# A change to a kernel

A Trainium2 kernel in raw Bass. Each change is traced through the code before it is run; then its result is given, and at the end why.

## The inputs

From the reference program:

~~~python
kernel_name = 'mk_adaln_ffn_d2_seqx_r8_7c649d'
~~~

The reference program's inputs, by name, type and shape:

~~~text
x: float32 [64, 32, 512]
cond_512: float32 [64, 64]
L0_cond_weights: float32 [4, 32, 32, 3]
L0_cond_biases: float32 [4, 32]
L0_cond_mod_w: float32 [4, 32, 64]
L0_cond_mod_b: float32 [4, 32]
L0_ffn_gate_w: float32 [16, 512]
L0_ffn_bias: float32 [16]
L0_ffn_Wg: float32 [16, 256, 512]
L0_ffn_Wu: float32 [16, 256, 512]
L0_ffn_Wd: float32 [16, 512, 256]
L0_ffn_Sg: float32 [256, 512]
L0_ffn_Su: float32 [256, 512]
L0_ffn_Sd: float32 [512, 256]
L1_cond_weights: float32 [4, 32, 32, 3]
L1_cond_biases: float32 [4, 32]
L1_cond_mod_w: float32 [4, 32, 64]
L1_cond_mod_b: float32 [4, 32]
L1_ffn_W_base: float32 [512, 512]
L1_ffn_b_base: float32 [512]
L1_ffn_W_gate: float32 [8, 512]
L1_ffn_A: float32 [8, 16, 512]
L1_ffn_B: float32 [8, 512, 16]
~~~

## The kernel

This version passes the check below. Parts that the changes do not touch are left out, as marked.

~~~python
import numpy as np
from contextlib import ExitStack
import concourse.bass as bass
import concourse.mybir as mybir
P = 128
B, C, L = 64, 32, 512
SPG = P // C
NG = B * C // P
STYLE, LAYERS, TAPS = 64, 4, 3
NTAP = 18
HC = L // P
E0, TOP0, I0 = 16, 4, 256
IC = I0 // P
E1, R1, TOP1 = 8, 16, 2
GU = 2 * I0
PACK = HC * (L + E1 + E1 * R1) + L
# ... lines 17 to 23 stand in the diff
EPS = 1e-8
BLUR = 0.125
C_ID, C_TRI, C_ONE = 0, P, 2 * P
C_E = 3 * P
# ... lines 28 to 34 stand in the diff
    ADD, SUB, MUL = ALU.add, ALU.subtract, ALU.mult
    ds = bass.ds
    ctx = ExitStack()
    with ctx:
        top = [nc.sbuf_base]
        def at(name, shape, dt, offset=None):
            size = int(np.prod(shape[1:])) * 4
            if offset is None:
                offset = (top[0] + 31) // 32 * 32
                top[0] = offset + size
            return nc.alloc_sbuf_tensor_at(name, shape, dt, offset=offset), offset
        def new(name, shape, dt=F):
            return at(name, shape, dt)[0]
# ... lines 48 to 50 left out
        in3, in3_at = at("in3", [P, 2, 2, 2, PADDED], R)
        in4, in4_at = at("in4", [P, 2, 2, 2, PADDED], R)
        SLOT = 2 * PACK
        in34_end = top[0]
        pack, pack_at = at("pack", [P, 3, 2, PACK], R, (in34_end - SLOT * 4) // 32 * 32)
        assert pack_at >= in3_at
        top[0] = pack_at + 3 * SLOT * 4
        rawp, rawp_at = at("rawp", [P, 2, PACK], F)
# ... lines 59 to 73 stand in the diff
        styl = new("styl", [STYLE, B])
        mod_s = new("mod_s", [P, 2, LAYERS, NG])
        dem = new("dem", [P, 2, LAYERS, NG])
        dtmp = new("dtmp", [P, 2, LAYERS, NG])
        scl = new("scl", [P, 2, LAYERS, NG])
        bia = new("bia", [P, 2, LAYERS, NG])
        edge = new("edge", [P, 2, NG])
        gateF = new("gateF", [P, HC, E0])
        gateT = new("gateT", [P, 2, HC, E0], R)
        gbias = new("gbias", [P, E0])
        tg = new("tg", [P, 2, E0])
        sc = new("sc", [P, 2, E0])
# ... lines 86 to 92 stand in the diff
        tabf = new("tabf", [1, 3, TILES])
        tab = new("tab", [1, 3, TILES], I)
        idx = new("idx", [P, 2, TOP0], I)
# ... lines 96 to 102 stand in the diff
        for c in range(2):
            t_, o_ = at(f"craw{c}", [P, 15, P], F, o); craw.append(t_); o += 15 * P * 4
            t_, o_ = at(f"cf{c}", [P, NTAP, P], F, o); cf.append(t_); o += NTAP * P * 4
            t_, o_ = at(f"cu{c}", [P, 2, 2, TAPS, P], F, o); cu.append(t_); o += 12 * P * 4
# ... lines 107 to 137 stand in the diff
        def hold(eng, semaphore, count):
            eng.wait_ge(semaphore, count)
            eng.nop(nofuse=True)
        def sem(name):
            return ctx.enter_context(nc.semaphore(name))
# ... lines 143 to 151 left out
        s_scales = sem("scales_ready")
        s_taps = [sem(f"taps_ready{c}") for c in range(2)]
        s_pads = sem("pads_zeroed")
# ... lines 155 to 157 left out
        s_split = [sem(f"split_done{c}") for c in range(2)]
        s_conv = [sem(f"conv_bank{c}") for c in range(2)]
# ... lines 160 to 162 left out
        s_xtl = [sem(f"xt_low{c}") for c in range(2)]
        s_gate = [sem(f"gate_sums{c}") for c in range(2)]
        s_tanh = sem("gate_tanh")
        s_score = sem("score_steps")
# ... lines 167 to 177 stand in the diff
        s_pk = sem("pack_ready")
        s_tx = [sem(f"tile_in{u}") for u in range(2)]
        s_txt = sem("tile_xt")
        s_txh = sem("tile_xt_high")
# ... lines 182 to 189 left out
        s_ty = sem("tile_y")
        s_tys = [sem(f"tile_saved{u}") for u in range(2)]
# ... lines 192 to 206 left out
        NB = NG // 2
        BANKS = 12
        CREDIT = 2
        def body_loop(eng, body, first=0):
            with eng.Fori(first, NB - 1) as i:
                body(i, False)
            body(NB - 1, True)
# ... lines 214 to 224 left out
        def _(sp):
            sp.dma_start(con[:, :], a["consts"]).then_inc(s_const, 16)
# ... lines 227 to 232 left out
            sp.dma_start(gbias[:, :], a["gate_bias"]).then_inc(s_const, 16)
            sp.dma_start(bb[:, :], a["base_bias"]).then_inc(s_const, 16)
            for g in range(2):
                sp.dma_start(xrow[:, g, :], a["x"][g]).then_inc(s_x[0][g], 16)
            for u in range(2):
                sp.sem_inc(s_saved[u], 16)
            def chain0(i, last):
                if not last:
                    for u in range(2):
                        sp.wait_ge(s_val[0], BANKS * i + 1 + u)
                        sp.dma_start(xrow[:, u, :], a["x"][ds(2 * i + 2 + u, 1), :, :].rearrange("a p l -> p (a l)"))\
                          .then_inc(s_x[0][u], 16)
                for u in range(2):
                    sp.wait_ge(s_crow[0], 2 * i + u + 1)
                    sp.dma_start(xtok[ds((2 * i + u) * P, P), :], crow[:, u, :]).then_inc(s_saved[u], 16)
            body_loop(sp, chain0)
            for u in range(2):
                sp.wait_ge(s_saved[u], 16 * (NB + 1))
            def load(h, u, src, row, free=True):
                if free:
                    sp.wait_ge(s_txt, 2 * h + u - 1)
                sp.dma_start(tin[:, u, :], src[ds(row, P), :]).then_inc(s_tx[u], 16)
            for u in range(2):
                load(0, u, xtok, u * P, free=False)
            with sp.Fori(0, NG // 2 - 1) as i:
# ... lines 258 to 266 stand in the diff
                for u in range(2):
                    load(NG // 2 + i + 1, u, xs, block_of(2 * i + 2 + u))
            for u in range(2):
                sp.wait_ge(s_tys[u], 16 * ((NG + TILES) // 2 + 1))
            sp.wait_ge(s_pk, NPACK)
            def load1(g, u):
                sp.dma_start(xrow[:, u, :], a["x"][ds(g, 1), :, :].rearrange("a p l -> p (a l)"))\
                  .then_inc(s_x[1][u], 16)
                sp.dma_start(gath[:, u, TOP0, :], ytok[ds(g * P, P), :]).then_inc(s_gsh[u], 16)
            def keep_x1(g, u):
                sp.wait_ge(s_comb, g + 1)
                sp.dma_start(x1d[ds(g * P, P), :], xrow[:, u, :]).then_inc(s_x1s[u], 16)
# ... lines 279 to 282 left out
            for u in range(2):
                sp.sem_inc(s_out[u], 16)
            def residual(i):
                for u in range(2):
                    hold(sp, s_x1s[u], 16 * i + 16)
                    sp.wait_ge(s_fin, 2 * i + u + 1)
                    sp.dma_start(res[:, u, :], x1d[ds((2 * i + u) * P, P), :]).then_inc(s_res[u], 16)
            def store_out(i):
                for u in range(2):
                    sp.wait_ge(s_fin, 2 * i + u + 1 + CREDIT)
                    sp.dma_start(out[ds((2 * i + u) * P, P), :], yo[:, u, :]).then_inc(s_out[u], 16)
            def next_in(i):
                for u in range(2):
                    hold(sp, s_x1s[u], 16 * i + 16)
                    sp.wait_ge(s_val[1], BANKS * i + 1 + u)
# ... lines 298 to 308 left out
            for u in range(2):
                sp.wait_ge(s_out[u], 16 * (NB + 1))
        def chain_scalar(act, c):
            def body(i, last, late):
                k = 0
                for layer, u, h in ([(0, 0, 0), (0, 1, 0)] + [(1, u, h) for u in range(2) for h in range(2)]
# ... lines 315 to 318 left out
                    act.wait_ge(s_split[c], BANKS * i + k)
# ... lines 320 to 331 left out
                if not last:
                    for u in range(2):
                        k += 1
                        act.wait_ge(s_split[c], BANKS * i + k)
# ... lines 336 to 360 left out
        def split(dve, c, n, slot_, dst):
# ... lines 362 to 364 left out
            dve.tensor_tensor(dst(1), val[:, slot_, :], dst(0).bitcast(F), SUB).then_inc(s_split[c], 1)
# ... lines 366 to 393 left out
        def products(pe, dst, terms, start=True, stop=True):
            n = len(terms) * len(PARTS)
            k = 0
            for lhs, rhs in terms:
                for p, q in PARTS:
                    mm = pe.matmul(dst, lhs(p), rhs(q), start=start and k == 0, stop=stop and k == n - 1)
                    k += 1
            return mm
        def chain_tensor(pe, c):
            def tap(n):
                return lambda p: taps[c][:, p, n, :]
            def body(i, last, late):
                for u in range(2):
                    pe.wait_ge(s_split[c], BANKS * i + 1 + u)
                    products(pe, bank[BANK_OF[0][u][0]][:, :],
                             [(tap(k), lambda p, u=u, k=k: in1[:, u, p, k:k + L]) for k in range(TAPS)])\
                        .then_inc(s_conv[c], 1)
                    late(1 + u)
                for u in range(2):
                    pe.wait_ge(s_split[c], BANKS * i + 3 + u)
                    for h in range(2):
                        products(pe, bank[BANK_OF[1][u][h]][:, :],
                                 [(tap(3 + 4 - 2 * k + h), lambda p, u=u, k=k: in2[:, u, p, k:k + L])
                                  for k in range(TAPS)]).then_inc(s_conv[c], 1)
                    late(4 + 2 * u)
                for u in range(2):
                    pe.wait_ge(s_split[c], BANKS * i + 6 + 2 * u)
                    for h, where in ((0, ((1, 0), (0, 1), (1, 1))), (1, ((0, 1), (1, 1), (0, 2)))):
                        products(pe, bank[BANK_OF[2][u][h]][:, :],
                                 [(tap(9 + k), lambda p, u=u, s=s, q=q: in3[:, u, s, p, q:q + L])
                                  for k, (s, q) in enumerate(where)]).then_inc(s_conv[c], 1)
                    late(8 + 2 * u)
                for u in range(2):
                    pe.wait_ge(s_split[c], BANKS * i + 10 + 2 * u)
                    products(pe, bank[BANK_OF[3][u][0]][:, :],
                             [(tap(12 + r), lambda p, u=u, r=r: in4[:, u, r % 2, p, r // 2:r // 2 + L])
                              for r in range(6)]).then_inc(s_conv[c], 1)
                    late(11 + u)
# ... lines 432 to 438 stand in the diff
                    mm = pe.transpose(bank[6 + u][:, j * P:(j + 1) * P], crow[:, u, j * P:(j + 1) * P], ident)
                mm.then_inc(s_xt[c], 1)
        def XT(u):
            return [(lambda p, j=j: xT[:, u, p, j, :]) for j in range(HC)]
        @block.scalar
        def _(act):
            act.wait_ge(s_dvar, 1)
            act.activation(dtmp[:, :, :, :], dem[:, :, :, :], ACT.Sqrt).then_inc(s_root, 1)
            act.wait_ge(s_scales, 1)
            def late0(i):
                def late(k):
                    if k == 2:
                        chain_xt_high(act, 0, i)
                    if k == 6:
                        for u in range(2):
                            act.wait_ge(s_gate[0], 2 * i + u + 1)
                            act.activation(tg[:, u, :], bank[6 + u][:, 0:E0], ACT.Tanh, scale=0.5)\
                               .then_inc(s_tanh, 1)
# ... lines 457 to 460 left out
            act.sem_inc(s_ty, CREDIT)
# ... lines 462 to 469 left out
            def silu(h, u):
                act.wait_ge(s_tup, 2 * h + u + 1)
                act.activation(sg[:, u, :], bank[u][:, 0:I0], ACT.Silu).then_inc(s_tsg, 1)
            def rows(h, u):
                act.wait_ge(s_tdn, 2 * h + u + 1)
                act.wait_ge(s_tys[u], 16 * h + 16)
                act.activation(ty[:, u, :], bank[4 + u][:, :], ACT.Copy).then_inc(s_ty, 1)
            for u in range(2):
                act.sem_inc(s_tys[u], 16)
            def save(h, u, dst, k):
                hold(act, s_ty, 2 * h + u + 1 + CREDIT)
                act.dma_start(dst[ds(k * P, P), :], ty[:, u, :]).then_inc(s_tys[u], 16)
            def tiles(h0, n, dst):
                xt_high(h0, 0)
                xt_high(h0, 1)
                silu(h0, 0)
                with act.Fori(0, n - 1) as i:
                    h = h0 + i
                    xt_high(h + 1, 0)
                    zt_high(h, 0)
                    silu(h, 1)
                    rows(h, 0)
                    xt_high(h + 1, 1)
                    save(h, 0, dst, 2 * i)
                    zt_high(h, 1)
                    silu(h + 1, 0)
                    rows(h, 1)
                    save(h, 1, dst, 2 * i + 1)
                h = h0 + n - 1
                zt_high(h, 0)
                silu(h, 1)
                rows(h, 0)
                save(h, 0, dst, 2 * n - 2)
                zt_high(h, 1)
                rows(h, 1)
                save(h, 1, dst, 2 * n - 1)
            tiles(0, NG // 2, ytok)
            tiles(NG // 2, TILES // 2, ys)
            def late1(i):
                def late(k):
                    if k == 2:
                        chain_xt_high(act, 1, i)
                    if k == 6:
                        for u in range(2):
                            act.wait_ge(s_lmax, 2 * i + u + 1)
                            act.activation(lg[:, u, 8:16], bank[6 + u][:, 0:E1], ACT.Exp, bias=lg[:, u, 1:2],
                                           accum_out=lg[:, u, 2:3]).then_inc(s_exp, 1)
                    if k == 10:
                        for u in range(2):
                            act.wait_ge(s_ht, 2 * i + u + 1)
                            act.activation(hwT[:, u, 0, :], bank[6 + u][:, HT:HT + P], ACT.Copy).then_inc(s_hth, 1)
# ... lines 521 to 524 left out
        def _(pe):
            pe.wait_ge(s_setup_in[0], 48)
            sview = styl[:, :].rearrange("k (g b) -> k b g", b=SPG)
            for c in range(2):
                for layer in range(LAYERS):
                    for b in range(SPG):
                        mm = pe.matmul(bank[0][:, (c * LAYERS + layer) * NG:(c * LAYERS + layer + 1) * NG],
                                       modT[:, c, layer, b, :], sview[:, b, :], start=b == 0, stop=b == SPG - 1)
            mm.then_inc(s_sty, 1)
            pe.wait_ge(s_sq, 1)
            for c in range(2):
                for layer in range(LAYERS):
                    n = (c * LAYERS + layer) * NG
                    mm = pe.matmul(bank[1][:, n:n + NG], csq[c][:, layer, :], dtmp[:, c, layer, :],
                                   start=True, stop=True)
            mm.then_inc(s_dsum, 1)
            pe.wait_ge(s_taps[0], 1)
            pe.wait_ge(s_pads, 1)
            pe.wait_ge(s_const, 64)
            def late0(i):
                def late(k):
                    if k == 2:
                        chain_turn(pe, 0, i)
                    if k == 4:
                        for u in range(2):
                            pe.wait_ge(s_xtl[0], 2 * i + u + 1)
# ... lines 551 to 563 stand in the diff
                mm.then_inc(s_txt, 1)
            def up(h, u, package, half):
                ready, where = package
                if half == 0:
                    hold(pe, s_pk, ready)
                    pe.wait_ge(s_txl, 2 * h + u + 1)
                js = range(HC // 2) if half == 0 else range(HC // 2, HC)
                mm = products(pe, bank[u][:, :],
                              [(XT(u)[j], lambda p, j=j: where(p, j * GU)) for j in js],
                              start=half == 0, stop=half == 1)
                if half == 1:
                    mm.then_inc(s_tup, 1)
            def turn_z(h, u):
                pe.wait_ge(s_tz, 2 * h + u + 1)
                for j in range(IC):
                    mm = pe.transpose(bank[2 + u][:, j * P:(j + 1) * P], z[:, u, j * P:(j + 1) * P], ident)
                mm.then_inc(s_tzt, 1)
# ... lines 581 to 587 left out
            def tiles(h0, n, package):
                turn(h0, 0)
                turn(h0, 1)
                w0 = package(0)
                up(h0, 0, w0, 0)
                up(h0, 0, w0, 1)
                with pe.Fori(0, n - 1) as i:
                    h = h0 + i
                    turn(h + 1, 0)
                    w1 = package(2 * i + 1)
                    up(h, 1, w1, 0)
                    turn_z(h, 0)
                    w0 = package(2 * i)
                    up(h, 1, w1, 1)
                    down(h, 0, w0)
                    turn(h + 1, 1)
                    w2 = package(2 * i + 2)
                    up(h + 1, 0, w2, 0)
                    turn_z(h, 1)
                    up(h + 1, 0, w2, 1)
                    down(h, 1, w1)
                h = h0 + n - 1
                w0, w1 = package(2 * n - 2), package(2 * n - 1)
                up(h, 1, w1, 0)
                turn_z(h, 0)
                up(h, 1, w1, 1)
                down(h, 0, w0)
                turn_z(h, 1)
                down(h, 1, w1)
            tiles(0, NG // 2, lambda k: (1, lambda p, n: pack[:, place(0), p, n:n + 512]))
            pe.wait_ge(s_route, 1)
# ... lines 619 to 625 left out
            pe.wait_ge(s_pads, 2)
# ... lines 627 to 677 left out
        def _(dve):
            count = [0]
            def link(ins):
                count[0] += 1
                ins.then_inc(s_chain, 1)
                dve.wait_ge(s_chain, count[0])
            tt, ts = dve.tensor_tensor, dve.tensor_scalar
# ... lines 685 to 693 left out
            for c in range(2):
                dve.wait_ge(s_setup_in[1 + c], 16)
                w, q = craw[c], csq[c]
                for lay, src in ((0, 0), (1, 12), (2, 6), (3, 9)):
                    for k in range(3):
                        ins = dve.scalar_tensor_tensor(out=q[:, 3 * lay + k, :], in0=w[:, src + k, :],
# ... lines 700 to 709 left out
            for c in range(2):
                for lay in range(LAYERS):
                    n = (c * LAYERS + lay) * NG
                    ins = ts(mod_s[:, c, lay, :], bank[0][:, n:n + NG], vec[:, c, 0, lay:lay + 1], None, ADD)
            link(ins)
            tt(dtmp[:, :, :, :], mod_s[:, :, :, :], mod_s[:, :, :, :], MUL).then_inc(s_sq, 1)
            dsum = dem[:, :, :, :].rearrange("p c l g -> p (c l g)")
            dve.wait_ge(s_dsum, 1)
            ts(dsum, bank[1][:, 0:2 * LAYERS * NG], EPS, None, ADD).then_inc(s_dvar, 1)
# ... lines 719 to 727 left out
            for c in range(2):
                into = [mod_s[:, c, 0, :], dem[:, c, 1, :], mod_s[:, c, 2, :], mod_s[:, c, 3, :]]
                outof = [dem[:, c, 0, :], mod_s[:, c, 1, :], dem[:, c, 2, :], dem[:, c, 3, :]]
                for lay in range(LAYERS - 1):
                    tt(scl[:, c, lay, :], outof[lay], into[lay + 1], MUL)
                    link(ts(bia[:, c, lay, :], into[lay + 1], vec[:, c, 1, lay:lay + 1],
                            2.0 if lay == 1 else 1.0, MUL, MUL))
                dve.tensor_copy(scl[:, c, 3, :], outof[3])
                link(ts(edge[:, c, :], bia[:, c, 1, :], 1.75 / 2.0, None, MUL))
            dve.wait_ge(s_const, 64)
# ... lines 738 to 839 stand in the diff
                   xT[:, u, 0, :, :].rearrange("p c t -> p (c t)").bitcast(F), SUB).then_inc(s_txl, 1)
            def zt_low(h, u):
                dve.wait_ge(s_tzh, 2 * h + u + 1)
                tt(zT[:, u, 1, :, :].rearrange("p c t -> p (c t)"), bank[2 + u][:, 0:I0],
                   zT[:, u, 0, :, :].rearrange("p c t -> p (c t)").bitcast(F), SUB).then_inc(s_tzl, 1)
# ... lines 845 to 873 stand in the diff
                g = 2 * h + u
                dve.wait_ge(s_x[1][u], 16 * h + 16)
                dve.wait_ge(s_gsh[u], 16 * h + 16)
                step(tt(xrow[:, u, :], xrow[:, u, :], gath[:, u, TOP0, :], ADD))
                dve.wait_ge(s_gat[u], 16 * TOP0 * (h + 1))
                for k in range(TOP0):
                    ins = dve.scalar_tensor_tensor(out=xrow[:, u, :], in0=gath[:, u, k, :],
# ... lines 881 to 884 left out
                ins.then_inc(s_comb, 1)
# ... lines 886 to 888 left out
            def body1(i, last, late):
                k = 0
                def step(ins):
                    nonlocal k
                    k += 1
                    ins.then_inc(s_chain, 1)
                    hold(dve, s_chain, start1 + 2 * TOP0 * i + k)
# ... lines 896 to 899 left out
            def late1(i):
                n = 0
                def step(ins):
                    nonlocal n
                    n += 1
                    ins.then_inc(s_low, 1)
                    hold(dve, s_low, LOW_STEPS * i + n)
                def largest(u):
                    dve.wait_ge(s_gate[1], 2 * i + u + 1)
                    step(dve.tensor_reduce(lg[:, u, 0:1], bank[6 + u][:, 0:E1], AX.X, ALU.max))
                    ts(lg[:, u, 1:2], lg[:, u, 0:1], -1.0, None, MUL).then_inc(s_lmax, 1)
# ... lines 911 to 939 left out
                def result(u):
# ... lines 941 to 944 left out
                    tt(yo[:, u, :], yo[:, u, :], res[:, u, :], ADD).then_inc(s_fin, 1)
# ... lines 946 to 957 left out
        def _(pool):
            count = [0]
            def link(ins):
                count[0] += 1
                ins.then_inc(s_pchain, 1)
                pool.wait_ge(s_pchain, count[0])
# ... lines 964 to 971 left out
            def load_pack(h, b):
                pool.dma_start(raws[b], whole(3 * h + b)).then_inc(s_raw[b], 16)
            def high_pack(h, b):
                pool.dma_start(pack[:, place(b), 0, :], whole(3 * h + b)).then_inc(s_pk_hi[b], 16)
            def split_pack(h, b):
                hold(pool, s_raw[b], 16 * h + 16)
                hold(pool, s_pk_hi[b], 16 * h + 16)
                pool.tensor_tensor(pack[:, place(b), 1, :], raws[b], pack[:, place(b), 0, :].bitcast(F), SUB)\
                    .then_inc(s_pk, 1)
                pool.wait_ge(s_pk, 3 * h + b + 1)
            pool.wait_ge(s_val[0], 1)
            for b in (0, 2):
                load_pack(0, b)
# ... lines 985 to 1008 stand in the diff
                    hold(pool, s_pool_in[u], 16 * i + 16)
# ... lines 1010 to 1020 stand in the diff
                high_pack(h, b)
                split_pack(h, b)
                if more:
                    load_pack(h + 1, b)
            with pool.Fori(0, NPACK // 3 - 2) as j:
                for b in range(3):
                    package(j + 1, b, True)
            for b in range(3):
# ... lines 1029 to 1036 stand in the diff
                    pool.indirect_dma_start(out=gath[:, u, k, :], out_offset=None, in_=ys,
                                            in_offset=bass.IndirectOffsetOnAxis(ap=idx[:, u, k:k + 1], axis=0))\
                        .then_inc(s_gat[u], 16)
            for u in range(2):
                gather(u, u)
            with pool.Fori(0, NB - 1) as i:
# ... lines 1043 to 1045 left out
def laid_out(x, cond_512, w):
    f = np.float32
    arr = {}
    arr["x"] = np.ascontiguousarray(x).reshape(NG, P, L)
    con = np.zeros((P, C_END), f)
    con[:, C_ID:C_ID + P] = np.eye(P)
    con[:, C_TRI:C_TRI + P] = np.triu(np.ones((P, P)), 1)
    con[:, C_ONE:C_ONE + P] = 1
    con[:, C_E:C_E + E0] = np.arange(E0)
# ... lines 1055 to 1060 stand in the diff
    vec = np.zeros((P, 2, 2, LAYERS), f)
    for c in range(2):
        mw, mb = w[f"L{c}_cond_mod_w"], w[f"L{c}_cond_mod_b"]
        for b in range(SPG):
# ... lines 1065 to 1107 left out
~~~

## The check

Each version is built for the chip and then run in the instruction-level simulator with its race detector on. The run must end, and the outputs must be finite and agree with the reference within bounds. A version can fail by a data race, a semaphore race, a deadlock, NaN or inf, wrong values, a read of memory that it has not written, or a refusal by the build. The simulator fills memory that was never written with NaN and refuses most reads of bytes that still belong to an earlier tile.

## Change 1, to the kernel above

~~~diff
--- before.py
+++ after.py
@@ -17,7 +17,8 @@
 DOWN = HC * GU
 NPACK = 1 + E0 + 1
 TILES = NG * TOP0 + E0
-SPARE = TILES * P
+CAP = NG * P
+SPARE = E0 * CAP
 ROWS = SPARE + E0 * P
 PADDED = L + 2
 CONV_SCALE = 1.0 / float(np.sqrt(C * TAPS ** 2))
@@ -28,7 +29,8 @@
 C_T = C_E + E0
 C_P = C_T + TILES
 C_SP = C_P + 1
-C_END = C_SP + E0
+C_FIRST = C_SP + E0
+C_END = C_FIRST + E0
 def build(nc, a, out):
     F, R, I, U = mybir.dt.float32, mybir.dt.float32r, mybir.dt.int32, mybir.dt.uint32
     ALU, ACT, AX = mybir.AluOpType, mybir.ActivationFunctionType, mybir.AxisListType
@@ -59,15 +61,15 @@
         raw1, _ = at("raw1", [P, PACK], F, in1_at)
         assert in1_at + PACK * 4 <= in3_at
         raws = [rawp[:, 0, :], raw1[:, :], rawp[:, 1, :]]
-        val = new("val", [P, 2, L])
-        xrow = new("xrow", [P, 2, L])
-        crow = new("crow", [P, 2, L])
+        val, val_at = at("val", [P, 2, L], F)
+        xrow, xrow_at = at("xrow", [P, 2, L], F)
+        crow, crow_at = at("crow", [P, 2, L], F)
         xT = new("xT", [P, 2, 2, HC, P], R)
         tin, tin_at = at("tin", [P, 2, L], F)
         sg = new("sg", [P, 2, I0])
         z, z_at = at("z", [P, 2, I0], F)
         zT, zT_at = at("zT", [P, 2, 2, IC, P], R)
-        ty, ty_at = at("ty", [P, 2, L], F)
+        ty = at("ty", [P, 2, L], F, crow_at)[0]
         con = new("con", [P, C_END])
         ident = con[:, C_ID:C_ID + P]
         vec = new("vec", [P, 2, 2, LAYERS])
@@ -86,7 +88,21 @@
         m8 = new("m8", [P, 2, 8])
         i8 = new("i8", [P, 2, 8], U)
         topv = new("topv", [P, NG, 8])
-        topi = new("topi", [P, NG, 8])
+        topi = new("topi", [P, NG, TOP0])
+        slots_f = new("slots_f", [P, NG, TOP0])
+        moved = new("moved", [P, NG, TOP0])
+        yslot = new("yslot", [P, NG, TOP0], I)
+        itop = new("itop", [P, 2, 8])
+        hot = new("hot", [P, 2, TOP0, E0])
+        picked = new("picked", [P, 2, E0])
+        before = new("before", [P, E0])
+        rank = new("rank", [P, 2, E0])
+        slotf = new("slotf", [P, 2, TOP0])
+        prow, prow_at = at("prow", [P, 2, L], F)
+        counts = new("counts", [P, E0])
+        plan = new("plan", [P, 10, E0])
+        plani = new("plani", [P, 2, E0], I)
+        wsum = new("wsum", [P, NG])
         wtok = new("wtok", [P, NG, TOP0])
         slot = new("slot", [P, NG, TOP0], I)
         padi = new("padi", [P, E0], I)
@@ -96,7 +112,7 @@
         bb = new("bb", [P, L])
         lg = new("lg", [P, 2, 64])
         i8b = new("i8b", [P, 2, 8], U)
-        zero = new("zero", [P, L])
+        nil = new("nil", [P, 1])
         warm = new("warm", [P, 2])
         o = in34_end
         craw, cf, cu, csq = [], [], [], []
@@ -107,31 +123,22 @@
             t_, o_ = at(f"csq{c}", [P, 12, P], F, o); csq.append(t_); o += 12 * P * 4
         assert o <= rawp_at + 2 * PACK * 4, (o, rawp_at + 2 * PACK * 4)
         modT, _ = at("modT", [STYLE, 2, LAYERS, SPG, P], F, in3_at)
-        o = in3_at
-        GE = [P, NG, E0]
-        oh = []
-        for k in range(TOP0):
-            oh.append(at(f"oh{k}", GE, F, o)[0]); o += NG * E0 * 4
-        rt = []
-        for k in range(9):
-            rt.append(at(f"rt{k}", GE, F, o)[0]); o += NG * E0 * 4
-        small = [at(f"rs{k}", [P, E0], F, o + k * E0 * 4)[0] for k in range(12)]
-        smalli = [at(f"rsi{k}", [P, E0], I, o + (12 + k) * E0 * 4)[0] for k in range(4)]
-        o += 16 * E0 * 4
-        assert o <= in3_at + 2 * 2 * 2 * PADDED * 4
-        cmp_t = at("cmp_t", [1, TILES, E0], F, in4_at)[0]
         res = at("res", [P, 2, L], F, tin_at)[0]
         hw = at("hw", [P, 2, P], F, z_at)[0]
         hwT = at("hwT", [P, 2, 2, P], R, zT_at)[0]
-        yo = at("yo", [P, 2, L], F, ty_at)[0]
+        yo = at("yo", [P, 2, L], F, prow_at)[0]
+        hot_all = at("hot_all", [P, NG, TOP0, E0], F, val_at)[0]
+        zero = at("zero", [P, L], F, xrow_at + L * 4)[0]
+        cmp_t = at("cmp_t", [1, TILES, E0], F, val_at)[0]
         gath = at("gath", [P, 2, TOP0 + 1, L], F, rawp_at)[0]
         assert top[0] <= nc.sbuf_usable_end, (top[0], nc.sbuf_usable_end)
         bank = [ctx.enter_context(nc.psum_tensor(f"bank{k}", [P, 512], F)) for k in range(8)]
         xtok = nc.dram_tensor("token_x", (NG * P, L), F).ap()
         ytok = nc.dram_tensor("token_y", (NG * P, L), F).ap()
         xs = nc.dram_tensor("sorted_x", (ROWS, L), F).ap()
-        ys = nc.dram_tensor("sorted_y", (TILES * P, L), F).ap()
+        ys = nc.dram_tensor("tile_y", (TILES * P, L), F).ap()
         x1d = nc.dram_tensor("x1_rows", (NG * P, L), F).ap()
+        RANK = P
         HT = 2 * P
         def place(package):
             return (package + 2) % 3
@@ -167,11 +174,17 @@
         s_low = sem("low_rank_steps")
         s_saved = [sem(f"crow_saved{u}") for u in range(2)]
         s_hot = sem("one_hots")
-        s_cnt = sem("counts")
+        s_rank = sem("ranks")
+        s_slots = sem("slots_ready")
+        s_padi = sem("padding_rows")
+        s_yslot = sem("result_rows")
+        s_cnt = sem("counts_summed")
+        s_counts = sem("counts_ready")
         s_route = sem("routing_ready")
         s_pool_in = [sem(f"scatter_rows_in{u}") for u in range(2)]
         s_idx = sem("index_columns")
-        s_scat = sem("scattered")
+        s_scat = [sem(f"scattered{u}") for u in range(2)]
+        s_padded = sem("padding_scattered")
         s_zero = sem("zero_rows")
         s_raw = [sem(f"raw_pack_in{u}") for u in range(3)]
         s_pk_hi = [sem(f"pack_high{u}") for u in range(3)]
@@ -258,9 +271,11 @@
                 for u in range(2):
                     load(i + 1, u, xtok, (2 * i + 2 + u) * P)
             sp.wait_ge(s_route, 1)
-            sp.wait_ge(s_scat, 16 * (NG * TOP0 + E0))
+            for u in range(2):
+                sp.wait_ge(s_scat[u], 16 * TOP0 * NB)
+            sp.wait_ge(s_padded, 16 * E0)
             def block_of(t):
-                return sp.value_load(tab[0:1, 1, ds(t, 1)], min_val=0, max_val=(TILES - 1) * P)
+                return sp.value_load(tab[0:1, 1, ds(t, 1)], min_val=0, max_val=SPARE - P)
             for u in range(2):
                 load(NG // 2, u, xs, block_of(u))
             with sp.Fori(0, TILES // 2 - 1) as i:
@@ -432,7 +447,9 @@
             return body
         def chain_turn(pe, c, i):
             for u in range(2):
-                if c == 1:
+                if c == 0:
+                    pe.wait_ge(s_slots, i + 1)
+                else:
                     pe.wait_ge(s_fin, 2 * i + u + 1)
                 pe.wait_ge(s_crow[c], 2 * i + u + 1)
                 for j in range(HC):
@@ -551,13 +568,23 @@
                             products(pe, bank[6 + u][:, 0:E0],
                                      [(x, lambda p, j=j: gateT[:, p, j, :]) for j, x in enumerate(XT(u))])\
                                 .then_inc(s_gate[0], 1)
+                    if k == 10:
+                        pe.wait_ge(s_hot, i + 1)
+                        for u in range(2):
+                            dst = bank[6][:, RANK + u * E0:RANK + (u + 1) * E0]
+                            pe.matmul(dst, con[:, C_TRI:C_TRI + P], picked[:, u, :], start=True, stop=False)
+                            if u == 1:
+                                pe.matmul(dst, con[:, C_ONE:C_ONE + P], picked[:, 0, :], start=False, stop=False)
+                            mm = pe.matmul(dst, con[:, C_ONE:C_ONE + P], before[:, :], start=False, stop=True)
+                        mm.then_inc(s_rank, 1)
                 return late
             staggered(pe, chain_tensor(pe, 0), late0)
-            pe.wait_ge(s_hot, 1)
-            hot = rt[0][:, :, :].rearrange("p g e -> p (g e)")
-            pe.matmul(bank[0][:, 0:NG * E0], con[:, C_TRI:C_TRI + P], hot, start=True, stop=True)
-            pe.matmul(bank[1][:, 0:NG * E0], con[:, C_ONE:C_ONE + P], hot, start=True, stop=True).then_inc(s_cnt, 1)
+            pe.wait_ge(s_slots, NB + 1)
+            pe.matmul(bank[6][:, 0:E0], con[:, C_ONE:C_ONE + P], before[:, :], start=True, stop=True)\
+              .then_inc(s_cnt, 1)
             def turn(h, u):
+                if isinstance(h, int) and h == 0 and u == 0:
+                    pe.wait_ge(s_counts, 1)
                 pe.wait_ge(s_tx[u], 16 * h + 16)
                 for j in range(HC):
                     mm = pe.transpose(bank[6 + u][:, j * P:(j + 1) * P], tin[:, u, j * P:(j + 1) * P], ident)
@@ -738,102 +765,125 @@
             link(dve.tensor_copy(gateT[:, 0, :, :], gateF[:, :, :]))
             link(tt(gateT[:, 1, :, :], gateF[:, :, :], gateT[:, 0, :, :].bitcast(F), SUB))
             clear_pads()
-            dve.memset(zero[:, :], 0.0).then_inc(s_zero, 1)
+            dve.memset(before[:, :], 0.0)
+            dve.memset(nil[:, :], 0.0).then_inc(s_zero, 1)
             dve.wait_ge(s_zero, 1)
             build_taps(dve, 0, link)
             dve.wait_ge(s_taps[0], 1)
-            dve.tensor_copy(tg[:, 0, 0:1], zero[:, 0:1]).then_inc(s_scales, 1)
+            dve.tensor_copy(tg[:, 0, 0:1], nil[:, :]).then_inc(s_scales, 1)
             dve.wait_ge(s_scales, 1)
-            dve.tensor_copy(tg[:, 0, 0:1], zero[:, 0:1]).then_inc(s_pads, 1)
-            STEPS = 8
+            dve.tensor_copy(tg[:, 0, 0:1], nil[:, :]).then_inc(s_pads, 1)
+            dve.sem_inc(s_slots, 1)
+            STEPS = 10
             def late0(i):
+                n = 0
+                def step(ins):
+                    nonlocal n
+                    n += 1
+                    ins.then_inc(s_score, 1)
+                    hold(dve, s_score, STEPS * i + n)
+                shape = [P, 2, TOP0, E0]
+                def choose():
+                    dve.wait_ge(s_tanh, 2 * i + 2)
+                    step(ts(sc[:, :, :], tg[:, :, :], 0.5, 0.5, MUL, ADD))
+                    step(tt(sc[:, :, :], sc[:, :, :], gbias[:, :].rearrange("p (a e) -> p a e", a=1)
+                            .broadcast_to([P, 2, E0]), ADD))
+                    dve.max(m8[:, 0, :], sc[:, 0, :])
+                    step(dve.max(m8[:, 1, :], sc[:, 1, :]))
+                    dve.max_index(i8[:, 0, :], m8[:, 0, :], sc[:, 0, :])
+                    step(dve.max_index(i8[:, 1, :], m8[:, 1, :], sc[:, 1, :]))
+                    dve.tensor_copy(topv[:, ds(2 * i, 2), :], m8[:, :, :])
+                    step(dve.tensor_copy(itop[:, :, :], i8[:, :, :]))
+                    dve.tensor_copy(topi[:, ds(2 * i, 2), :], itop[:, :, 0:TOP0])
+                    step(tt(hot[:, :, :, :], con[:, C_E:C_E + E0].rearrange("p (a b e) -> p a b e", a=1, b=1)
+                            .broadcast_to(shape),
+                            itop[:, :, 0:TOP0].rearrange("p u (k a) -> p u k a", a=1).broadcast_to(shape),
+                            ALU.is_equal))
+                    dve.tensor_reduce(picked[:, :, :], hot[:, :, :, :].rearrange("p u k e -> p u e k"), AX.X, ADD)\
+                       .then_inc(s_hot, 1)
+                def place_rows():
+                    dve.wait_ge(s_rank, i + 1)
+                    tt(rank[:, :, :], bank[6][:, RANK:RANK + 2 * E0].rearrange("p (u e) -> p u e", u=2),
+                       con[:, C_FIRST:C_FIRST + E0].rearrange("p (a e) -> p a e", a=1)
+                       .broadcast_to([P, 2, E0]), ADD)
+                    step(tt(before[:, :], before[:, :], picked[:, 0, :], ADD))
+                    step(tt(hot[:, :, :, :], hot[:, :, :, :],
+                            rank[:, :, :].rearrange("p u (a e) -> p u a e", a=1).broadcast_to(shape), MUL))
+                    step(tt(before[:, :], before[:, :], picked[:, 1, :], ADD))
+                    step(dve.tensor_reduce(slotf[:, :, :], hot[:, :, :, :], AX.X, ADD))
+                    dve.tensor_copy(slot[:, ds(2 * i, 2), :], slotf[:, :, :]).then_inc(s_slots, 1)
                 def late(k):
-                    n = 0
-                    def step(ins):
-                        nonlocal n
-                        n += 1
-                        ins.then_inc(s_score, 1)
-                        hold(dve, s_score, STEPS * i + n)
                     if k == 2:
                         chain_xt_low(dve, 0, i)
-                    if k == 8:
-                        for u in range(2):
-                            g = 2 * i + u
-                            dve.wait_ge(s_tanh, g + 1)
-                            step(ts(sc[:, u, :], tg[:, u, :], 0.5, 0.5, MUL, ADD))
-                            step(tt(sc[:, u, :], sc[:, u, :], gbias[:, :], ADD))
-                            step(dve.max(m8[:, u, :], sc[:, u, :]))
-                            step(dve.max_index(i8[:, u, :], m8[:, u, :], sc[:, u, :]))
-                            dve.tensor_copy(topv[:, ds(g, 1), :].rearrange("p a k -> p (a k)"), m8[:, u, :])
-                            dve.tensor_copy(topi[:, ds(g, 1), :].rearrange("p a k -> p (a k)"), i8[:, u, :])
+                    if k == 6:
+                        choose()
+                    if k == 10:
+                        place_rows()
                 return late
             staggered(dve, chain_vector(dve, 0), late0)
-            link(dve.tensor_copy(rt[8][:, :, :], con[:, C_E:C_E + E0].rearrange("p (a e) -> p a e", a=1)
-                                 .broadcast_to([P, NG, E0])))
-            den = small[0][:, :]
-            link(dve.tensor_reduce(den, topv[:, :, 0:TOP0], AX.X, ADD))
-            link(ts(den, den, 1e-20, None, ADD))
-            link(dve.reciprocal(den, den))
-            for k in range(TOP0):
-                tt(wtok[:, :, k], topv[:, :, k], den, MUL)
-                link(tt(oh[k][:, :, :], rt[8][:, :, :], topi[:, :, k:k + 1].broadcast_to([P, NG, E0]), ALU.is_equal))
-            M, base, S, tmp, cnt, alt = rt[0], rt[1], rt[2], rt[3], rt[4], rt[5]
-            link(tt(M[:, :, :], oh[0][:, :, :], oh[1][:, :, :], ADD))
-            link(tt(M[:, :, :], M[:, :, :], oh[2][:, :, :], ADD))
-            tt(M[:, :, :], M[:, :, :], oh[3][:, :, :], ADD).then_inc(s_hot, 1)
             dve.wait_ge(s_cnt, 1)
-            link(dve.tensor_copy(cnt[:, :, :].rearrange("p g e -> p (g e)"), bank[1][:, 0:NG * E0]))
-            src, dst, d = cnt, base, 1
-            while d < NG:
-                dve.tensor_copy(dst[:, 0:d, :], src[:, 0:d, :])
-                link(tt(dst[:, d:NG, :], src[:, d:NG, :], src[:, 0:NG - d, :], ADD))
-                src, dst, d = dst, (alt if src is cnt else src), 2 * d
-            incl = src
-            total = small[1][:, :]
-            link(dve.tensor_copy(total, incl[:, NG - 1, :]))
-            link(tt(S[:, :, :], incl[:, :, :], cnt[:, :, :], SUB))
-            link(tt(S[:, :, :].rearrange("p g e -> p (g e)"), S[:, :, :].rearrange("p g e -> p (g e)"),
-                    bank[0][:, 0:NG * E0], ADD))
-            tiles_i, tiles_f = smalli[0][:, :], small[2][:, :]
-            link(ts(small[3][:, :], total, float(P - 1), None, ADD))
-            link(dve.tensor_copy(tiles_i, small[3][:, :]))
-            link(ts(smalli[1][:, :], tiles_i, 7, None, ALU.logical_shift_right))
-            link(dve.tensor_copy(tiles_f, smalli[1][:, :]))
-            link(ts(tiles_f, tiles_f, 1.0, None, ALU.max))
-            src, dst, d = small[2], small[4], 1
-            while d < E0:
-                dve.tensor_copy(dst[:, 0:d], src[:, 0:d])
-                link(tt(dst[:, d:E0], src[:, d:E0], src[:, 0:E0 - d], ADD))
-                src, dst, d = dst, (small[5] if src is small[2] else src), 2 * d
-            ends = src
-            starts = small[6]
-            link(tt(starts[:, :], ends[:, :], tiles_f, SUB))
-            first_row = small[7]
-            link(ts(first_row[:, :], starts[:, :], float(P), None, MUL))
-            link(tt(S[:, :, :], S[:, :, :], first_row[:, :].rearrange("p (a e) -> p a e", a=1)
-                    .broadcast_to([P, NG, E0]), ADD))
-            for k in range(TOP0):
-                link(tt(tmp[:, :, :], oh[k][:, :, :], S[:, :, :], MUL))
-                link(dve.tensor_reduce(small[8][:, :], tmp[:, :, :], AX.X, ADD))
-                link(dve.tensor_copy(slot[:, :, k], small[8][:, :]))
-            link(ts(small[8][:, :], total, con[:, C_P:C_P + 1], None, ADD))
-            link(ts(small[9][:, :], tiles_f, float(P), None, MUL))
-            link(tt(small[10][:, :], small[8][:, :], small[9][:, :], ALU.is_lt))
-            link(tt(small[8][:, :], small[8][:, :], first_row[:, :], ADD))
-            link(tt(small[8][:, :], small[8][:, :], con[:, C_SP:C_SP + E0], SUB))
-            link(tt(small[8][:, :], small[8][:, :], small[10][:, :], MUL))
-            link(tt(small[8][:, :], small[8][:, :], con[:, C_SP:C_SP + E0], ADD))
-            link(dve.tensor_copy(padi[:, :], small[8][:, :]))
+            dve.tensor_copy(counts[:, :], bank[6][:, 0:E0]).then_inc(s_counts, 1)
+            dve.wait_ge(s_counts, 1)
+            v = [plan[:, k, :] for k in range(10)]
+            n_tiles, starts, t0, t1, inside = v[0], v[1], v[2], v[3], v[4]
+            def plan_padding():
+                link(ts(t0, counts[:, :], float(P - 1), None, ADD))
+                link(dve.tensor_copy(plani[:, 0, :], t0))
+                link(ts(plani[:, 1, :], plani[:, 0, :], 7, None, ALU.logical_shift_right))
+                link(dve.tensor_copy(n_tiles, plani[:, 1, :]))
+                link(ts(n_tiles, n_tiles, 1.0, None, ALU.max))
+                link(ts(t0, counts[:, :], con[:, C_P:C_P + 1], None, ADD))
+                link(ts(t1, n_tiles, float(P), None, MUL))
+                link(tt(inside, t0, t1, ALU.is_lt))
+                link(tt(t0, t0, con[:, C_FIRST:C_FIRST + E0], ADD))
+                link(tt(t0, t0, con[:, C_SP:C_SP + E0], SUB))
+                link(tt(t0, t0, inside, MUL))
+                link(tt(t0, t0, con[:, C_SP:C_SP + E0], ADD))
+                dve.tensor_copy(padi[:, :], t0).then_inc(s_padi, 1)
+                dve.wait_ge(s_padi, 1)
+            def plan_starts():
+                src, dst, d = 0, 5, 1
+                while d < E0:
+                    dve.tensor_copy(plan[:, dst, 0:d], plan[:, src, 0:d])
+                    link(tt(plan[:, dst, d:E0], plan[:, src, d:E0], plan[:, src, 0:E0 - d], ADD))
+                    src, dst, d = dst, dst + 1, 2 * d
+                assert src == 8
+                link(tt(starts, v[8], n_tiles, SUB))
+                dve.memset(plan[:, 9, 0:1], 0.0)
+                link(tt(plan[:, 9, 1:E0], starts[:, 0:E0 - 1], starts[:, 1:E0], SUB))
+                link(ts(plan[:, 9, 1:E0], plan[:, 9, 1:E0], float(P), float(CAP), MUL, ADD))
             t_iota = con[0:1, C_T:C_T + TILES]
-            link(tt(cmp_t[:, :, :], t_iota.rearrange("p (t a) -> p t a", a=1).broadcast_to([1, TILES, E0]),
-                    starts[0:1, :].rearrange("p (a e) -> p a e", a=1).broadcast_to([1, TILES, E0]), ALU.is_ge))
-            dve.tensor_reduce(tabf[:, 0, :], cmp_t[:, :, :], AX.X, ADD)
-            link(ts(small[11][:, 0:1], ends[:, E0 - 1:E0], -1.0, None, ADD))
-            ts(tabf[:, 1, :], t_iota, small[11][0:1, 0:1], float(P), ALU.min, MUL)
-            dve.memset(tabf[:, 2, E0:TILES], 0.0)
-            link(ts(tabf[:, 2, 0:E0], starts[0:1, :], float(NG), None, ADD))
-            dve.tensor_copy(tab[:, :, :], tabf[:, :, :]).then_inc(s_route, 1)
-            dve.wait_ge(s_route, 1)
+            by_tile = [1, TILES, E0]
+            def plan_packages():
+                link(tt(cmp_t[:, :, :], t_iota.rearrange("p (t a) -> p t a", a=1).broadcast_to(by_tile),
+                        starts[0:1, :].rearrange("p (a e) -> p a e", a=1).broadcast_to(by_tile), ALU.is_ge))
+                link(dve.tensor_reduce(tabf[:, 0, :], cmp_t[:, :, :], AX.X, ADD))
+            def plan_rows():
+                link(tt(cmp_t[:, :, :], cmp_t[:, :, :],
+                        plan[0:1, 9, :].rearrange("p (a e) -> p a e", a=1).broadcast_to(by_tile), MUL))
+                link(dve.tensor_reduce(tabf[:, 2, :], cmp_t[:, :, :], AX.X, ADD))
+            def plan_table():
+                link(ts(t0[:, 0:1], v[8][:, E0 - 1:E0], -1.0, None, ADD))
+                link(ts(tabf[:, 1, :], t_iota, t0[0:1, 0:1], float(P), ALU.min, MUL))
+                link(tt(tabf[:, 1, :], tabf[:, 1, :], tabf[:, 2, :], ADD))
+                link(ts(tabf[:, 2, 0:E0], starts[0:1, :], float(NG), None, ADD))
+                dve.tensor_copy(tab[:, :, :], tabf[:, :, :]).then_inc(s_route, 1)
+                dve.wait_ge(s_route, 1)
+            chosen_all = [P, NG, TOP0, E0]
+            def plan_results():
+                link(ts(t0, starts, float(P), None, MUL))
+                link(tt(t0, t0, con[:, C_FIRST:C_FIRST + E0], SUB))
+                link(tt(hot_all[:, :, :, :], con[:, C_E:C_E + E0].rearrange("p (a b e) -> p a b e", a=1, b=1)
+                        .broadcast_to(chosen_all),
+                        topi[:, :, :].rearrange("p g (k a) -> p g k a", a=1).broadcast_to(chosen_all),
+                        ALU.is_equal))
+            def plan_results_rows():
+                link(tt(hot_all[:, :, :, :], hot_all[:, :, :, :],
+                        t0.rearrange("p (a b e) -> p a b e", a=1, b=1).broadcast_to(chosen_all), MUL))
+                dve.tensor_copy(slots_f[:, :, :], slot[:, :, :])
+                link(dve.tensor_reduce(moved[:, :, :], hot_all[:, :, :, :], AX.X, ADD))
+                link(tt(moved[:, :, :], moved[:, :, :], slots_f[:, :, :], ADD))
+                dve.tensor_copy(yslot[:, :, :], moved[:, :, :]).then_inc(s_yslot, 1)
             def xt_low(h, u):
                 dve.wait_ge(s_txh, 2 * h + u + 1)
                 tt(xT[:, u, 1, :, :].rearrange("p c t -> p (c t)"), bank[6 + u][:, :],
@@ -845,29 +895,40 @@
             def gated(h, u):
                 dve.wait_ge(s_tsg, 2 * h + u + 1)
                 tt(z[:, u, :], bank[u][:, I0:GU], sg[:, u, :], MUL).then_inc(s_tz, 1)
-            def tiles(h0, n):
-                xt_low(h0, 0)
-                xt_low(h0, 1)
-                gated(h0, 0)
-                with dve.Fori(0, n - 1) as i:
-                    h = h0 + i
+            def tiles(h0, n, between=()):
+                def pair(h):
                     xt_low(h + 1, 0)
                     zt_low(h, 0)
                     gated(h, 1)
                     xt_low(h + 1, 1)
                     zt_low(h, 1)
                     gated(h + 1, 0)
+                xt_low(h0, 0)
+                xt_low(h0, 1)
+                gated(h0, 0)
+                for k, part in enumerate(between):
+                    part()
+                    pair(h0 + k)
+                if len(between) < n - 1:
+                    with dve.Fori(len(between), n - 1) as i:
+                        pair(h0 + i)
                 h = h0 + n - 1
                 zt_low(h, 0)
                 gated(h, 1)
                 zt_low(h, 1)
-            tiles(0, NG // 2)
+            tiles(0, NG // 2, (plan_padding, plan_starts, plan_packages, plan_rows, plan_table,
+                             plan_results, plan_results_rows))
             tiles(NG // 2, TILES // 2)
             dve.wait_ge(s_pk, NPACK)
             dve.wait_ge(s_tdn, NG + TILES)
             clear_pads()
-            dve.tensor_copy(tg[:, 0, 0:1], zero[:, 0:1]).then_inc(s_pads, 1)
+            dve.tensor_copy(tg[:, 0, 0:1], nil[:, :]).then_inc(s_pads, 1)
             dve.sem_inc(s_fin, CREDIT)
+            link(dve.tensor_reduce(wsum[:, :], topv[:, :, 0:TOP0], AX.X, ADD))
+            link(ts(wsum[:, :], wsum[:, :], 1e-20, None, ADD))
+            link(dve.reciprocal(wsum[:, :], wsum[:, :]))
+            link(tt(wtok[:, :, :], topv[:, :, 0:TOP0], wsum[:, :].rearrange("p (g a) -> p g a", a=1)
+                    .broadcast_to([P, NG, TOP0]), MUL))
             start1 = count[0] + 2 * TOP0
             LOW_STEPS = 12
             def combine(h, u, step):
@@ -985,24 +1046,16 @@
                 high_pack(0, b)
             split_pack(0, 0)
             load_pack(1, 0)
-            pool.wait_ge(s_conv[0], BANKS * NB)
-            pool.wait_ge(s_split[0], BANKS * NB)
-            pool.wait_ge(s_route, 1)
-            load_pack(0, 1)
-            high_pack(0, 1)
-            for b in (1, 2):
-                split_pack(0, b)
-                load_pack(1, b)
-            pool.wait_ge(s_route, 1)
-            for u in range(2):
-                pool.wait_ge(s_saved[u], 16 * (NB + 1))
-                pool.dma_start(xrow[:, u, :], xtok[u * P:(u + 1) * P, :]).then_inc(s_pool_in[u], 16)
-            for e in range(E0):
-                pool.indirect_dma_start(out=xs, out_offset=bass.IndirectOffsetOnAxis(ap=padi[:, e:e + 1], axis=0),
-                                        in_=zero[:, :], in_offset=None).then_inc(s_scat, 16)
-            def scatters(i, last):
+            def scatters(i, first=False):
                 for u in range(2):
                     g = 2 * i + u
+                    if not first:
+                        hold(pool, s_scat[u], 16 * TOP0 * i)
+                    hold(pool, s_saved[u], 16 * i + 32)
+                    pool.dma_start(prow[:, u, :], xtok[ds(g * P, P), :]).then_inc(s_pool_in[u], 16)
+                for u in range(2):
+                    g = 2 * i + u
+                    hold(pool, s_slots, i + 2)
                     pool.tensor_copy(idx[:, u, :], slot[:, ds(g, 1), :].rearrange("p a k -> p (a k)"))\
                         .then_inc(s_idx, 1)
                     pool.wait_ge(s_idx, g + 1)
@@ -1010,11 +1063,24 @@
                     for k in range(TOP0):
                         pool.indirect_dma_start(out=xs,
                                                 out_offset=bass.IndirectOffsetOnAxis(ap=idx[:, u, k:k + 1], axis=0),
-                                                in_=xrow[:, u, :], in_offset=None).then_inc(s_scat, 16)
-                    hold(pool, s_scat, 16 * (E0 + TOP0) + 16 * TOP0 * g)
-                    if not last:
-                        pool.dma_start(xrow[:, u, :], xtok[ds((g + 2) * P, P), :]).then_inc(s_pool_in[u], 16)
-            body_loop(pool, scatters)
+                                                in_=prow[:, u, :], in_offset=None).then_inc(s_scat[u], 16)
+            scatters(0, first=True)
+            with pool.Fori(1, NB - 1) as i:
+                scatters(i)
+            pool.wait_ge(s_conv[0], BANKS * NB)
+            pool.wait_ge(s_split[0], BANKS * NB)
+            load_pack(0, 1)
+            high_pack(0, 1)
+            scatters(NB - 1)
+            link(pool.memset(zero[:, :], 0.0))
+            pool.wait_ge(s_padi, 1)
+            for e in range(E0):
+                pool.indirect_dma_start(out=xs, out_offset=bass.IndirectOffsetOnAxis(ap=padi[:, e:e + 1], axis=0),
+                                        in_=zero[:, :], in_offset=None).then_inc(s_padded, 16)
+            pool.wait_ge(s_route, 1)
+            for b in (1, 2):
+                split_pack(0, b)
+                load_pack(1, b)
             def package(h, b, more):
                 through = pool.value_load(tab[0:1, 2, ds(3 * h - 3 + b, 1)], min_val=NG, max_val=NG + TILES)
                 hold(pool, s_tdn, through)
@@ -1029,8 +1095,9 @@
                 package(NPACK // 3 - 1, b, False)
             for u in range(2):
                 pool.wait_ge(s_tys[u], 16 * ((NG + TILES) // 2 + 1))
+            pool.wait_ge(s_yslot, 1)
             def gather(g, u):
-                pool.tensor_copy(idx[:, u, :], slot[:, ds(g, 1), :].rearrange("p a k -> p (a k)"))\
+                pool.tensor_copy(idx[:, u, :], yslot[:, ds(g, 1), :].rearrange("p a k -> p (a k)"))\
                     .then_inc(s_idx, 1)
                 hold(pool, s_idx, NG + g + 1)
                 for k in range(TOP0):
@@ -1055,6 +1122,7 @@
     con[:, C_T:C_T + TILES] = np.arange(TILES)
     con[:, C_P] = np.arange(P)
     con[:, C_SP:C_SP + E0] = SPARE + np.arange(E0) * P + np.arange(P)[:, None]
+    con[:, C_FIRST:C_FIRST + E0] = np.arange(E0) * CAP
     arr["consts"] = con
     arr["style_t"] = np.ascontiguousarray(cond_512.T)
     mod = np.zeros((STYLE, 2, LAYERS, SPG, P), f)
~~~

### Trace

1. Hunks in order.
- Constants: `CAP = NG * P`, `SPARE = E0 * CAP`; `con` gains `C_FIRST`.
- Aliases: `ty` moves onto `crow`, `yo` onto new `prow`, `hot_all` and `cmp_t` onto `val`, `zero` onto `xrow` slot 1; the `oh`/`rt`/`small` tables over in3/in4 go.
- Semaphores: `s_rank`, `s_slots`, `s_padi`, `s_yslot`, `s_counts`, `s_padded`; `s_scat` splits by u.
- SP: new scatter waits and the `block_of` bound.
- PE: `chain_turn` waits on `s_slots`; rank matmuls in bank 6 columns 128..159; a counts matmul; `turn(0,0)` waits on `s_counts`.
- DVE: `nil`, `before`; `choose` at k=6, `place_rows` at k=10; planning spread through the tile loop; `wtok` later.
- Pool: scatters inside chain 0, padding later, `yslot` gathers.
- Host: `C_FIRST` values.

2. Sizes. NG=16, NB=8, TILES=80, CAP=2048, SPARE=32768, ROWS=34816. `hot_all` is 16*4*16*4 = 4096 B, exactly `val`. `cmp_t` is 80*16*4 = 5120 B, so 1024 B spill into `xrow` slot 0. `zero` begins 2048 B into `xrow`, so they stay apart. Removed `ty` and `zero` (6144 B) nearly pay for `prow` (4096 B) and the small tables; net growth is about 400 B. The total cannot be formed because some allocations are left out.

3. Is `crow` still in use when `ty` is written? SP waits `s_saved[u], 16 * (NB + 1)` before its first `load`; that load leads through `s_tx`, PE and `s_tdn` to `rows`. PE's turns of `crow` precede its tiles. In chain 1, `crow` depends on `s_x[1]`, whose load SP issues after `s_tys` reaches 16*49, the last `ty` store. Both directions are ordered.

4. `prow` against `yo`: SP waits `s_scat[u]` to 16*4*8 = 512 before any `xs` load, and the chain 1 writes of `yo` come long after. `zero` is memset after pool's `s_split[0]` wait of 96; `xrow` is released by `s_val[0]` (SP reloads on it), and splits follow those values. SP's `s_padded` wait of 256 covers its last DMA read before chain 1 reloads `xrow`. `cmp_t` and `hot_all` are used by DVE alone, after its chain 0.

5. DVE step count. `choose` has six: score scale, bias, second max, second max_index, `itop`, `hot`. `place_rows` has four: before+picked0, the product, before+picked1, reduce. The sum is 10 = `STEPS`, and `n` lives in `late0(i)`, so k=10 continues at 7. The unstepped `rank` write precedes the step 7 instruction on the same strict-FIFO engine, and that instruction's completion is awaited before `hot` times `rank`. The Trainium skill's VectorE page warns that DRAIN does not make a read-after-write safe and that a semaphore or one intervening op does; here both stand between.

6. Rank matmuls. For u=0: TRI*picked0 + ONE*before, start then stop. For u=1: TRI*picked1 + ONE*picked0 + ONE*before. The second start clears bank 6's bits when the first group is complete, so nothing is lost. TRI is `triu(..., 1)`, so lane m sums k<m: an exclusive rank. `before` was zeroed, and is updated only after `s_rank`, when PE has finished reading it. `picked` is rewritten for i+1 after steps 7 and 9.

7. Can PE or ACT touch bank 6 while DVE reads ranks? The rank matmul waits `s_hot, i + 1`, after both tanh reads (`s_tanh, 2 * i + 2`). The next bank 6 write is `chain_turn(i+1)`, which waits `s_slots` >= i+2; that count is initial 1 plus i+1 increments, each after the `rank` read. For i=0 the wait of 1 is met by `sem_inc`. After the chain PE waits 9, writes counts, and `turn(0,0)` waits `s_counts`. The second call has h=8, so the extra wait is not repeated.

8. Does moving `choose` to k=6 close a cycle? DVE needs ACT's tanh at late(6), which needs PE late(4), which needs DVE late(2). ACT's printed wait there is `s_split` at k, so it needs split 6; the k=2 exchange (`chain_xt_low` against ACT's late(2)) has the same form. PE late(10) needs splits up to 8 and `s_hot`; DVE late(10) needs PE late(10). No cycle is visible. `staggered` and the DVE calls of `late(k)` are left out, so where those calls fall is not proved.

9. Pool. `hold(s_saved[u], 16 * i + 32)`: initial 16 plus i+1 stores. i=0: 32; i=3: 80; i=7: 144. Could store i+1 help meet it? The initial 16 credit suggests a crow guard, but that guard is not printed; no fault shows. `s_scat[u]` >= 64*i precedes each `prow` and `idx` reuse, and exactly 64*i has been issued then, so the count is full. `s_slots` >= i+2 matches. `s_idx` ends at 16; gathers use NG+g+1.

10. Pool's early `high_pack(0, 1)` writes `place(1)` = 0, which overlays in3/in4. The dropped `s_route` wait protected the old tables there, now gone; `s_conv` and `s_split` at 96 cover the chain. `split_pack` order 0, 1, 2 is kept. `s_padi` comes from DVE's first part, which needs only `s_pk` 1, already given. Later parts need no pool result, so `s_route` arrives.

11. Planning arithmetic. `between` has seven parts and n-1 = 7, so all pairs are unrolled and the Fori vanishes; `link` counts stay Python numbers. Starts: 0→5→6→7→8, assertion met, `n_tiles` kept. Row 9 is 0, then 2048-128*n[e-1]; summed over reached experts it gives e*2048-128*starts[e]. Adding min(t,last)*128 gives the tile's row inside expert e, at most 32640 = SPARE-P. Surplus tiles repeat the last one.

12. Does `tabf` row 2 past E0, no longer zeroed, matter? `package` indexes 3h-3+b with h up to 5: at most 14, below 16. Rows 0..15 are replaced by starts+NG before `tab`. Padding rows count+p below 128*n are first+count+p, distinct; others go to spare rows below 34816. Every row a tile loads is written, an empty expert's tile included.

13. Gather rows: `yslot` = slot - e*2048 + 128*starts[e], matching `ys` stored by tile index. Pool waits `s_yslot`. `wtok` is linked before `start1` is taken, so that count includes it.

14. Operands: `hot` and `hot_all` use three free dimensions, matching the 3-D tensor_tensor patterns; both inputs start at partition 0. GpSimd touches only SBUF. `topi` holds four columns and is read as four.

15. No fault is shown. The riskiest access is bank 6 reuse across ranks, closed by `pe.wait_ge(s_slots, i + 1)`; next is `ty` over `crow`, closed by SP's `s_saved` wait. The residual doubt is `staggered` and omitted uses of removed names. The forecast is a pass.

Verdict before the run: it passes the check (chance of passing: 78 in 100).

### Result

The version passed the check.

## Why change 1 passed

A near version failed with a data race:

~~~text
PsumBankConflict: PSUM bank conflict (core 0): PE WRITE(bank6) and the earlier DVE READ(bank6) both use PSUM bank 6, partitions 0-31, and nothing orders them: the earlier instruction is DVE instruction #417 and engine PE is only synchronized with DVE instructions through #416.
Prior Instruction I-3795 : DVE TensorTensor wait:S[ranks]>=7 out=[dt.float32@rank_88_set:[[32, 128], [1, 32]]] in=[dt.float32@bank6_set+128:[[512, 128], [1, 32]], dt.float32@con_67_set+497:[[513, 128], [0, 2], [1, 16]]] op=AluOpType.add 
[cut]
~~~

From that version to this one (the hunks that bear on the fault; 12 others are left out):

~~~diff
--- before.py
+++ after.py
@@ -442,5 +448,7 @@
         def chain_turn(pe, c, i):
             for u in range(2):
-                if c == 1:
+                if c == 0:
+                    pe.wait_ge(s_slots, i + 1)
+                else:
                     pe.wait_ge(s_fin, 2 * i + u + 1)
                 pe.wait_ge(s_crow[c], 2 * i + u + 1)
@@ -575,5 +580,5 @@
                 return late
             staggered(pe, chain_tensor(pe, 0), late0)
-            pe.wait_ge(s_slots, NB)
+            pe.wait_ge(s_slots, NB + 1)
             pe.matmul(bank[6][:, 0:E0], con[:, C_ONE:C_ONE + P], before[:, :], start=True, stop=True)\
               .then_inc(s_cnt, 1)
@@ -769,4 +774,5 @@
             dve.wait_ge(s_scales, 1)
             dve.tensor_copy(tg[:, 0, 0:1], nil[:, :]).then_inc(s_pads, 1)
+            dve.sem_inc(s_slots, 1)
             STEPS = 10
             def late0(i):
@@ -1034,5 +1056,5 @@
                 for u in range(2):
                     g = 2 * i + u
-                    hold(pool, s_slots, i + 1)
+                    hold(pool, s_slots, i + 2)
                     pool.tensor_copy(idx[:, u, :], slot[:, ds(g, 1), :].rearrange("p a k -> p (a k)"))\
                         .then_inc(s_idx, 1)
~~~

The easiest place to break is bank 6. Iteration i's ranks stay in columns 128 to 159 until DVE's `tt(rank[:, :, :], bank[6][:, RANK:RANK + 2 * E0]` has read them, and iteration i+1's transposes write columns 0 to 511 of the same bank. In the passing version `pe.wait_ge(s_slots, i + 1)` holds those transposes. `dve.sem_inc(s_slots, 1)` meets the first wait, and each later increment sits on the `slot` copy. That copy follows the rank read and awaited steps on it.

In the near version `chain_turn` waited only on `s_crow[c]` for chain 0. Its message names DVE's `TensorTensor` reading `bank6_set+128`, with the wait `S[ranks]>=7`: the rank add of i = 6. PE was synchronized only through #416, the instruction before #417. The writing PE instruction is cut; it is likely a transpose of i = 7. The near version's counts matmul already waited `s_slots` for NB = 8, which follows that read.

The offset by one explains the companion edits to `NB + 1` and `i + 2`. The rule comes from the message and the PSUM page: two engines' accesses to one bank and quadrant must be ordered.

On a chip. No chip run of this version is shown, and a pass in the simulator leaves that open.

The trace in hindsight. The forecast was right. Step 7 decided it: it asked whether PE can write bank 6 while DVE reads ranks, and closed that with the initial increment plus one per iteration, reaching 9. Recounted: six and four score steps make 10, `s_tys` ends at 16*49, the highest row is 30720 + 1920 = 32640, and `C_FIRST` is 497, as the message shows.

Step 8 rested on the left-out `staggered` body and call order; the pass settles that no deadlock arose. Step 9 left the `crow` reuse guard unseen; the simulator reported no race there. Step 2 could form no space total; the build accepted it.

To carry over. When a result stays in a PSUM bank across iterations of a pipelined loop, check that the next iteration's first write to that bank waits on an increment made after the last read. When that wait needs an initial credit, recount every other wait on the same semaphore.
